# A change to a kernel

A Trainium2 kernel in raw Bass. Each change is traced through the code before it is run; then its result is given, and at the end why.

## The inputs

From the reference program:

~~~python
kernel_name = 'mk_lm_tower_d1_tok_ids1024_r4_b8a3a0'
~~~

The reference program's inputs, by name, type and shape:

~~~text
x: int32 [64, 128]
L0_tok_embedding: float32 [8000, 256]
L0_attn_W_in: float32 [256, 1024]
L0_attn_conv_w: float32 [512, 4]
L0_attn_conv_b: float32 [512]
L0_attn_W_xproj: float32 [512, 544]
L0_attn_W_dt: float32 [512, 512]
L0_attn_b_dt: float32 [512]
L0_attn_A_log: float32 [512, 16]
L0_attn_D: float32 [512]
L0_attn_W_out: float32 [512, 256]
L0_ffn_weight: float32 [256, 256]
L0_ffn_bias: float32 [256]
~~~

## The kernel

This version passes the check below. Parts that the changes do not touch are left out, as marked.

~~~python
import numpy as np
import concourse.bass as bass
from concourse import mybir
from contextlib import ExitStack
def mamba_fp6_tower(nc, ids, emb, w_in, conv_w, conv_b, w_bc3, w_xd_t, w_dt, b_dt, a_log, d_skip,
                    w_out, w_ffn, bias_ffn, spill, out):
    fp32 = mybir.dt.float32
    bf16 = mybir.dt.bfloat16
    i32 = mybir.dt.int32
    ALU = mybir.AluOpType
    ACT = mybir.ActivationFunctionType
    AX = mybir.AxisListType
    P = 128
    BATCH, L = out.shape[0], out.shape[1]
    DM = out.shape[2]
    VOCAB = emb.shape[0]
    KT = DM // P
    DT = w_in.shape[2] // (2 * P)
    DI = DT * P
    NS = a_log.shape[2]
    TAPS = conv_w.shape[2]
    NB = 4
    T = NB * L
    G = BATCH // NB
    BLK = 32
    NBLK = DM // BLK
# ... lines 27 to 29 left out
    PARTS = 3
    BC = 2 * NS
    ROUND = 1.5 * 2.0 ** 20
    EXPONENT = 0x7F800000
    DEC_RING, BX_RING, CH_RING, CB_RING = 2, 4, 2, 2
    LAG = 3
    ctx = ExitStack()
    with ctx:
        def sb(name, shape, dt=fp32):
            return ctx.enter_context(nc.sbuf_tensor(name, shape, dt))
        def pb(name, shape, dt=fp32):
            return ctx.enter_context(nc.psum_tensor(name, shape, dt))
        def sem(name):
            return ctx.enter_context(nc.semaphore(name))
        ids_sb = sb("ids_sb", [P, BATCH], i32)
        ids_now = sb("ids_now", [P, NB], i32)
        w_in_sb = sb("w_in_sb", [P, KT, 2 * DI])
        w_eff = sb("w_eff", [P, DT, DI])
        w_bc_sb = sb("w_bc_sb", [P, DT, PARTS * BC])
        w_out_sb = sb("w_out_sb", [P, DT, DM])
        w_ffn_t = sb("w_ffn_t", [P, KT, DM])
        conv_w_sb = sb("conv_w_sb", [P, DT, TAPS])
        conv_b_sb = sb("conv_b_sb", [P, DT])
# ... lines 53 to 59 stand in the diff
        ln_eps = sb("ln_eps", [P, NB])
        zero = sb("zero", [P, 1])
        held = sb("held", [P, 2])
        e = sb("e", [P, NB, DM])
        x_hat = sb("x_hat", [P, NB, DM])
        x_t = sb("x_t", [P, KT, T])
        cv = sb("cv", [P, DT, T])
        xc = sb("xc", [P, 2, DT, T])
        sz = sb("sz", [P, 2, DT, T])
        delta = sb("delta", [P, 2, DT, T])
        bc_parts = sb("bc_parts", [PARTS * BC, 2, T], bf16)
        bc_rest = sb("bc_rest", [PARTS * BC, T])
        dec = sb("dec", [P, DEC_RING, DT, T])
        bx = sb("bx", [P, BX_RING, DT, T])
        ch = sb("ch", [P, CH_RING, DT, T])
        cb = sb("cb", [P, CB_RING, T])
        yg = sb("yg", [P, DT, T])
        h = sb("h", [P, NB, DM])
        x2 = sb("x2", [P, NB, DM])
        v = sb("v", [P, NB, DM])
        c = sb("c", [P, NB, DM])
        xd_t = sb("xd_t", [P, KT, T])
# ... lines 82 to 92 left out
        y_ps = pb("y_ps", [P, DT, T])
        b_ps = pb("b_ps", [P, T])
        c_ps = pb("c_ps", [P, T])
        pj = [pb(f"pj{k}", [P, T]) for k in range(2)]
        w_xd_t_sb = bx[:, 0, :, :]
        w_dt_sb = bx[:, 1, :, :]
        wf = bx[:, 2, 0, 0:KT * DM].rearrange("p (a k) -> p a k", a=KT)
        wv = bx[:, 2, 1, 0:KT * DM].rearrange("p (a k) -> p a k", a=KT)
        wc = bx[:, 2, 2, 0:KT * DM].rearrange("p (a k) -> p a k", a=KT)
        loaded = sem("loaded")
        filled = sem("filled")
        consts_ready = sem("consts_ready")
        w_eff_ready = sem("w_eff_ready")
        w_eff_copied = sem("w_eff_copied")
        a_exp = sem("a_exp")
        wq = sem("wq")
# ... lines 109 to 114 stand in the diff
        out_stored = sem("out_stored")
        ln1_stats = sem("ln1_stats")
        ln1_mean = sem("ln1_mean")
        ln1_var = sem("ln1_var")
        ln1_rstd = sem("ln1_rstd")
        ln1_done = sem("ln1_done")
# ... lines 121 to 125 left out
        conv_done = sem("conv_done")
        xc_ready = sem("xc_ready")
        z_ready = sem("z_ready")
        sz_ready = sem("sz_ready")
        bc_ready = sem("bc_ready")
        part1 = sem("part1")
        rest1 = sem("rest1")
# ... lines 133 to 136 left out
        u_ready = sem("u_ready")
        u_used = sem("u_used")
# ... lines 139 to 141 left out
        b_bcast = sem("b_bcast")
        c_bcast = sem("c_bcast")
        c_copied = sem("c_copied")
# ... lines 145 to 153 stand in the diff
        ln2_stats = sem("ln2_stats")
        ln2_mean = sem("ln2_mean")
# ... lines 156 to 162 stand in the diff
        q_scaled = sem("q_scaled")
        q_exp = sem("q_exp")
        q_step = sem("q_step")
# ... lines 166 to 171 left out
        f_added = sem("f_added")
# ... lines 173 to 176 left out
        def over_dt(ap):
            return ap.unsqueeze(1).broadcast_to([P, DT, T])
        def over_blk(ap, n):
            return ap.unsqueeze(2).broadcast_to([P, n, BLK])
        def blocks(ap):
# ... lines 182 to 198 stand in the diff
                sp.dma_start(spill[g, :, :], e[:, :, :].rearrange("p b m -> p (b m)")).then_inc(spilled, 16)
            def load_residual(g, first):
                sp.wait_ge(spilled, 16 * (g + 1))
                if not first:
                    sp.wait_ge(out_stored, 16 * g)
                sp.dma_start(h[:, :, :].rearrange("p b m -> p (b m)"), spill[g, :, :]).then_inc(h_loaded, 16)
            def store_out(g):
                sp.wait_ge(f_added, 2 * (g + 1))
# ... lines 207 to 212 left out
            with sp.Fori(0, G - 3) as i:
# ... lines 214 to 216 left out
            load_residual(G - 2, False)
            store_out(G - 2)
            load_residual(G - 1, False)
            store_out(G - 1)
            sp.wait_ge(out_stored, 16 * G)
        @block.gpsimd
        def _(pool):
            pool.memset(ident[:, :], 0.0).then_inc(filled, 1)
            pool.memset(pick[:, :, :], 0.0).then_inc(filled, 1)
            pool.memset(dec[:, :, :, :].rearrange("p r d (b t) -> p (r d b) t", b=NB)[:, :, 0:1], 0.0)\
                .then_inc(consts_ready, 1)
# ... lines 228 to 233 stand in the diff
            for r in range(PARTS):
                if r:
                    pool.wait_ge(filled, 2 + r)
                pool.affine_select(out=pick[:, :, :], in_=pick[:, :, :], compare_op=ALU.not_equal, fill=1.0,
# ... lines 238 to 252 stand in the diff
                        out=e[:, j, :], out_offset=None, in_=emb,
                        in_offset=bass.IndirectOffsetOnAxis(ap=ids_now[:, j:j + 1], axis=0),
# ... lines 255 to 268 stand in the diff
                pool.tensor_tensor(rs2[:, :], ve2[:, :], neg_half[:, :], ALU.pow).then_inc(ln2_rstd, 1)
            def softplus_sum(g, q):
                pool.wait_ge(sp_ln, g + 1)
# ... lines 272 to 293 stand in the diff
                                   ALU.mult).then_inc(q_scaled, 1)
            def from_block_units(g):
# ... lines 296 to 337 stand in the diff
            act.mul(a_neg[:, :, :], a_neg[:, :, :], -1.0).then_inc(a_exp, 1)
            for k in range(DT):
                act.wait_ge(w_eff_ready, k + 1)
                act.copy(w_eff[:, k, :], y_ps[:, k, :]).then_inc(w_eff_copied, 1)
            act.wait_ge(w_ffn_turned, 1)
            act.copy(w_ffn_t[:, :, :], pj[0][:, 0:KT * DM].rearrange("p (a o) -> p a o", a=KT))\
# ... lines 344 to 350 stand in the diff
                act.wait_ge(xi_ready, DT * g + d + 1)
                if not first:
                    act.wait_ge(delta_ready, g)
                act.activation(cv[:, d, :], pj[d % 2][:, :], ACT.Identity, bias=conv_b_sb[:, d:d + 1],
                               scale=conv_w_sb[:, d, TAPS - 1:TAPS]).then_inc(tap_done, 1)
            def silu_z(g, d, q, old):
# ... lines 357 to 367 stand in the diff
                if old:
                    act.wait_ge(c_bcast, NS * (g - 1))
                act.copy(bc_parts[:, q, :], pj[0][0:PARTS * BC, :]).then_inc(part1, 1)
            def softplus_u(g, d, q, old):
                act.wait_ge(u_ready, DT * g + d + 1)
                if old:
                    act.wait_ge(decay_ready, NS * (g - 1))
                if d == 0:
                    act.wait_ge(xc_ready, g + 1)
                act.activation(delta[:, q, d, :], pj[(d + 1) % 2][:, :], ACT.Relu, bias=b_dt_sb[:, d:d + 1])
                act.activation(cv[:, d, :], pj[(d + 1) % 2][:, :], ACT.Abs, bias=b_dt_sb[:, d:d + 1])\
                    .then_inc(u_used, 1)
            def softplus_ln(g):
                act.wait_ge(u_used, DT * (g + 1))
                act.activation(cv[:, :, :], cv[:, :, :], ACT.Exp, scale=-1.0).then_inc(sp_exp, 1)
# ... lines 383 to 393 stand in the diff
                    act.wait_ge(delta_ready, g + 1)
                if not isinstance(s, int) or s >= DEC_RING:
                    act.wait_ge(scanned, s + 1 - DEC_RING)
                for d in range(DT):
                    last = act.activation(seq(dec[:, n % DEC_RING, d, :])[:, :, 1:L],
                                          seq(delta[:, q, d, :])[:, :, 1:L], ACT.Exp,
                                          scale=a_neg[:, d, n:n + 1])
                last.then_inc(decay_ready, 1)
            def copy_t2(g, k):
                act.wait_ge(t2_ready, KT * g + k + 1)
                act.copy(xd_t[:, k, :], pj[(k + 1) % 2][:, :]).then_inc(t2_copied, 1)
            for k in range(KT):
# ... lines 406 to 442 stand in the diff
            for k in range(KT):
                copy_t2(G - 1, k)
# ... lines 445 to 451 stand in the diff
                                     start=(j == 0), stop=(j == DT - 1))
                last.then_inc(w_eff_ready, 1)
            pe.wait_ge(wq, 8)
            for a in range(KT):
                for k in range(KT):
                    last = pe.transpose(pj[0][:, k * DM + a * P:k * DM + (a + 1) * P],
                                        wf[:, a, k * P:(k + 1) * P], ident[:, :])
            last.then_inc(w_ffn_turned, 1)
            pe.wait_ge(w_ffn_copied, 1)
            pe.wait_ge(w_eff_copied, DT)
            pe.wait_ge(filled, 2 + PARTS)
# ... lines 463 to 518 stand in the diff
                if not (isinstance(s, int) and s == 0):
# ... lines 520 to 536 stand in the diff
                    pe.wait_ge(gated, g + 1)
# ... lines 538 to 544 stand in the diff
                        last = pe.matmul(pj[k][:, j * DM:(j + 1) * DM], yg[:, d, t0:t0 + P], w_out_sb[:, d, :],
                                         start=(d == 0), stop=(d == DT - 1))
                last.then_inc(o_ready, 1)
            def turn_xd(g, k, proj):
# ... lines 549 to 555 stand in the diff
                    last = pe.transpose(pj[(k + 1) % 2][:, j * P:(j + 1) * P], x2[:, j, k * P:(k + 1) * P],
                                        ident[:, :])
                last.then_inc(t2_ready, 1)
# ... lines 559 to 617 stand in the diff
                turn_xd(G - 1, k, False)
            for k in range(2):
                project_ffn(G - 1, k)
# ... lines 621 to 627 stand in the diff
            dve.tensor_scalar(scale[:, 0:NW], amax[:, 0:NW], 1.0 / FP6_MAX, TINY, ALU.mult, ALU.max).then_inc(wq, 1)
            dve.wait_ge(wq, 2)
            dve.reciprocal(inv[:, 0:NW], scale[:, 0:NW]).then_inc(wq, 1)
            dve.wait_ge(wq, 3)
            dve.tensor_tensor(blocks(wv), blocks(wf), over_blk(inv[:, 0:NW], NW), ALU.mult).then_inc(wq, 1)
# ... lines 633 to 635 left out
            dve.tensor_scalar(wc, wc, 1.0, ROUND, ALU.max, ALU.mult).then_inc(wq, 1)
            dve.wait_ge(wq, 6)
            dve.tensor_tensor(wv, wv, wc, ALU.add).then_inc(q_up, 1)
            dve.wait_ge(q_up, 1)
            dve.tensor_tensor(wv, wv, wc, ALU.subtract).then_inc(wq, 1)
# ... lines 641 to 646 stand in the diff
                    dve.bn_stats(st[:, j, :], src[:, j, :]).then_inc(stats, 1)
                dve.wait_ge(stats, NB * (g + 1))
                dve.tensor_copy(held[:, 0:1], zero[:, 0:1])
                for j in range(NB):
                    dve.bn_aggr(mv[:, j, :], st[:, j, :]).then_inc(mean, 1)
            def ln_apply(dst, src, mv, rs, done):
                for j in range(NB):
                    dve.tensor_scalar(dst[:, j, :], src[:, j, :], mv[:, j, 0:1], rs[:, j:j + 1],
                                      ALU.subtract, ALU.mult).then_inc(done, 1)
            def ln1_a(g):
                ln_stats(g, e, st1, mv1, ln1_stats, ln1_mean, e_gathered, 16 * NB * (g + 1))
            def ln1_b(g, first):
                dve.wait_ge(ln1_rstd, g + 1)
                if not first:
                    dve.wait_ge(xt_ready, KT * g)
                ln_apply(x_hat, e, mv1, rs1, ln1_done)
            def convolve(g, d):
                dve.wait_ge(tap_done, DT * g + d + 1)
                for back in range(1, TAPS):
                    if back > 1:
                        dve.wait_ge(conv_step, 2 * (DT * g + d) + back - 1)
                    acc = seq(cv[:, d, :])[:, :, back:L]
                    dve.scalar_tensor_tensor(out=acc, in0=seq(pj[d % 2][:, :])[:, :, 0:L - back],
                                             scalar=conv_w_sb[:, d, TAPS - 1 - back:TAPS - back], in1=acc,
                                             op0=ALU.mult, op1=ALU.add)\
# ... lines 672 to 678 stand in the diff
                dve.wait_ge(rest1, g + 1)
                dve.tensor_copy(bc_parts[BC:2 * BC, q, :], bc_rest[BC:2 * BC, :]).then_inc(part2, 1)
                dve.tensor_copy(bc_parts[2 * BC:3 * BC, q, :], bc_rest[2 * BC:3 * BC, :]).then_inc(part2, 1)
                dve.wait_ge(part2, 2 * (g + 1))
                dve.tensor_tensor(bc_rest[2 * BC:3 * BC, :], bc_rest[2 * BC:3 * BC, :],
                                  bc_parts[2 * BC:3 * BC, q, :], ALU.subtract).then_inc(rest2, 1)
                dve.wait_ge(rest2, g + 1)
                dve.tensor_copy(bc_parts[2 * BC:3 * BC, q, :], bc_rest[2 * BC:3 * BC, :]).then_inc(part3, 1)
                dve.wait_ge(part3, g + 1)
                dve.sem_inc(parts_ready, 1)
            def times_b(g, n, q):
                s = NS * g + n
                if n == 0:
# ... lines 692 to 698 stand in the diff
                s = NS * g + n
                dve.wait_ge(decay_ready, s + 1)
                dve.wait_ge(bx_done, s + 1)
# ... lines 702 to 714 stand in the diff
                part = h[:, 2 * k:2 * k + 2, :]
                dve.tensor_tensor(part, pj[k][:, :].rearrange("p (j m) -> p j m", j=2), part, ALU.add)\
# ... lines 717 to 723 stand in the diff
                dve.wait_ge(ln2_done, NB * (g + 1))
                dve.tensor_reduce(amax[:, :], blocks(x2[:, :, :]), AX.X, ALU.max, apply_absolute_value=True)\
                    .then_inc(q_amax, 1)
                dve.wait_ge(q_amax, g + 1)
                dve.tensor_scalar(scale[:, :], amax[:, :], 1.0 / FP6_MAX, TINY, ALU.mult, ALU.max)\
# ... lines 729 to 731 left out
            def to_grid(g):
# ... lines 733 to 736 left out
                dve.tensor_scalar(c[:, :, :], c[:, :, :], 1.0, ROUND, ALU.max, ALU.mult).then_inc(q_step, 1)
                dve.wait_ge(q_step, g + 1)
                dve.tensor_tensor(v[:, :, :], v[:, :, :], c[:, :, :], ALU.add).then_inc(q_up, 1)
                dve.wait_ge(q_up, g + 2)
# ... lines 741 to 747 stand in the diff
            ln1_a(0)
            ln1_b(0, True)
            for d in range(DT):
                convolve(0, d)
            split_bc(0, 0)
            dve.wait_ge(w_eff_ready, DT)
            dve.wait_ge(w_ffn_turned, 1)
            def group(g, par, ffn, proj):
                for n in range(NS):
# ... lines 757 to 787 stand in the diff
            ln2_b(G - 1)
            block_scales(G - 1)
            to_grid(G - 1)
            for k in range(2):
                add_ffn(G - 1, k)
def kernel(**inputs):
    import concourse.bacc as bacc
    from concourse.bass_utils import run_bass_kernel_spmd
    P, PARTS = 128, 3
# ... lines 797 to 806 left out
    arrays = {
# ... lines 808 to 812 left out
        "w_bc3": rows(np.concatenate([wx[:, di:]] * PARTS, axis=1)),
# ... lines 814 to 820 left out
        "bias_ffn": a["L0_ffn_bias"],
# ... lines 822 to 830 left out
~~~

## The check

Each version is built for the chip and then run in the instruction-level simulator with its race detector on. The run must end, and the outputs must be finite and agree with the reference within bounds. A version can fail by a data race, a semaphore race, a deadlock, NaN or inf, wrong values, a read of memory that it has not written, or a refusal by the build. The simulator fills memory that was never written with NaN and refuses most reads of bytes that still belong to an earlier tile. The race detector takes semaphore waits and drains, with what follows from them, as order. Queue order serves between TensorE's matmuls and transposes, except in the row-tile case below; on another engine it does not order a compute instruction's write after an earlier compute instruction's read, whatever the distance. It also counts as data races, when nothing orders them, two engines on one PSUM bank and 32-partition quadrant, reads included; two matmuls from different row tiles of one tiling mode into one bank and quadrant; and two Pool instructions in which different Q7 cores both read or both write the same 16 partitions, the cores being counted from each operand's start partition. A wait on an engine's compute instruction covers its earlier compute instructions. Most reads of SBUF or PSUM bytes last written under another tensor's name are refused, padding included.

## Change 1, to the kernel above

~~~diff
--- before.py
+++ after.py
@@ -53,7 +53,9 @@
         b_dt_sb = sb("b_dt_sb", [P, DT])
         a_neg = sb("a_neg", [P, DT, NS])
         d_sb = sb("d_sb", [P, DT])
-        bias_sb = sb("bias_sb", [P, DM])
+        bias_sb = sb("bias_sb", [1, DM])
+        ones = sb("ones", [1, P])
+        d_diag = sb("d_diag", [P, DT, P])
         ident = sb("ident", [P, P])
         pick = sb("pick", [PARTS * BC, BC, P], bf16)
         neg_half = sb("neg_half", [P, NB])
@@ -109,6 +111,7 @@
         w_ffn_turned = sem("w_ffn_turned")
         w_ffn_copied = sem("w_ffn_copied")
         e_cleared = sem("e_cleared")
+        ids_taken = sem("ids_taken")
         e_gathered = sem("e_gathered")
         spilled = sem("spilled")
         h_loaded = sem("h_loaded")
@@ -145,9 +148,10 @@
         decay_ready = sem("decay_ready")
         bx_done = sem("bx_done")
         scanned = sem("scanned")
-        weighted = sem("weighted")
+        weighted_pool = sem("weighted_pool")
+        weighted_dve = sem("weighted_dve")
         y_summed = sem("y_summed")
-        y_read = sem("y_read")
+        d_ready = sem("d_ready")
         gated = sem("gated")
         o_ready = sem("o_ready")
         o_added = sem("o_added")
@@ -156,7 +160,6 @@
         ln2_var = sem("ln2_var")
         ln2_rstd = sem("ln2_rstd")
         ln2_done = sem("ln2_done")
-        h_biased = sem("h_biased")
         q_amax = sem("q_amax")
         q_scale = sem("q_scale")
         q_inv = sem("q_inv")
@@ -182,17 +185,31 @@
             return ap.rearrange("p a (k s) -> p (a k) s", s=BLK)
         def groups(eng, body):
             body(0, 0, False, True)
-            with eng.Fori(0, (G - 2) // 2) as i:
-                body(2 * i + 1, 1, True, True)
+            body(1, 1, True, True)
+            with eng.Fori(0, (G - 4) // 2) as i:
                 body(2 * i + 2, 0, True, True)
-            body(G - 1, (G - 1) % 2, True, False)
+                body(2 * i + 3, 1, True, True)
+            body(G - 2, 0, True, True)
+            body(G - 1, 1, True, False)
+        def later(g):
+            return not (isinstance(g, int) and g == 0)
+        def on_dve(n):
+            return n % 4 == 2
+        ON_DVE = sum(on_dve(n) for n in range(NS))
+        def dve_count(g, n):
+            return ON_DVE * g + sum(on_dve(m) for m in range(n + 1)) - sum(on_dve(m % NS) for m in range(n + 1, 0))
+        def pool_count(g, n):
+            return (NS - ON_DVE) * g + sum(not on_dve(m) for m in range(n + 1)) \
+                - sum(not on_dve(m % NS) for m in range(n + 1, 0))
+        def cb_slot(n):
+            return sum(not on_dve(m) for m in range(n)) % CB_RING
         @block.sync
         def _(sp):
             for dst, src in ((ids_sb[:, :], ids), (w_in_sb[:, :, :], w_in), (conv_w_sb[:, :, :], conv_w),
                              (conv_b_sb[:, :], conv_b), (w_xd_t_sb, w_xd_t), (w_dt_sb, w_dt),
                              (w_bc_sb[:, :, :], w_bc3), (b_dt_sb[:, :], b_dt), (a_neg[:, :, :], a_log),
                              (d_sb[:, :], d_skip), (w_out_sb[:, :, :], w_out), (wf, w_ffn),
-                             (bias_sb[:, :], bias_ffn.partition_broadcast(P))):
+                             (bias_sb[:, :], bias_ffn.unsqueeze(0))):
                 sp.dma_start(dst, src).then_inc(loaded, 16)
             def spill_rows(g):
                 sp.wait_ge(e_gathered, 16 * NB * (g + 1))
@@ -228,6 +245,7 @@
             pool.memset(neg_half[:, :], -0.5).then_inc(consts_ready, 1)
             pool.memset(ln_eps[:, :], LN_EPS).then_inc(consts_ready, 1)
             pool.memset(zero[:, :], 0.0).then_inc(consts_ready, 1)
+            pool.memset(ones[:, :], 1.0).then_inc(consts_ready, 1)
             pool.wait_ge(filled, 2)
             pool.affine_select(out=ident[:, :], in_=ident[:, :], compare_op=ALU.not_equal, fill=1.0, base=0,
                                pattern=[[-1, P]], channel_multiplier=1).then_inc(consts_ready, 1)
@@ -238,15 +256,14 @@
                                    base=-BC * r, pattern=[[-1, BC], [0, P]], channel_multiplier=1)\
                     .then_inc(filled, 1)
             pool.wait_ge(loaded, ALL_LOADED)
-            pool.wait_ge(consts_ready, 5)
-            def gather(g, first):
-                if not first:
-                    pool.wait_ge(ln1_done, NB * g)
-                    pool.wait_ge(spilled, 16 * g)
-                none = zero[:, 0:1].broadcast_to([P, NB * DM]).rearrange("p (b m) -> p b m", b=NB)
-                pool.tensor_tensor(e[:, :, :], none, none, ALU.add).then_inc(e_cleared, 1)
-                pool.tensor_copy(ids_now[:, :], ids_sb[:, bass.ds(g * NB, NB)]).then_inc(e_cleared, 1)
-                pool.wait_ge(e_cleared, 2 * (g + 1))
+            pool.wait_ge(consts_ready, 6)
+            def gather(g):
+                if later(g):
+                    pool.wait_ge(e_gathered, 16 * NB * g)
+                pool.tensor_tensor(held[:, 1:2], zero[:, 0:1], zero[:, 0:1], ALU.add)
+                pool.tensor_copy(ids_now[:, :], ids_sb[:, bass.ds(g * NB, NB)]).then_inc(ids_taken, 1)
+                pool.wait_ge(ids_taken, g + 1)
+                pool.wait_ge(e_cleared, g + 1)
                 pool.tensor_tensor(held[:, 1:2], zero[:, 0:1], zero[:, 0:1], ALU.add)
                 for j in range(NB):
                     pool.indirect_dma_start(
@@ -255,14 +272,14 @@
                         bounds_check=VOCAB - 1, oob_is_err=False).then_inc(e_gathered, 16)
             def ln1(g):
                 pool.wait_ge(ln1_mean, NB * (g + 1))
-                if not (isinstance(g, int) and g == 0):
+                if later(g):
                     pool.wait_ge(ln1_done, NB * g)
                 pool.tensor_tensor(ve1[:, :], mv1[:, :, 1], ln_eps[:, :], ALU.add).then_inc(ln1_var, 1)
                 pool.wait_ge(ln1_var, g + 1)
                 pool.tensor_tensor(rs1[:, :], ve1[:, :], neg_half[:, :], ALU.pow).then_inc(ln1_rstd, 1)
             def ln2(g):
                 pool.wait_ge(ln2_mean, NB * (g + 1))
-                if not (isinstance(g, int) and g == 0):
+                if later(g):
                     pool.wait_ge(ln2_done, NB * g)
                 pool.tensor_tensor(ve2[:, :], mv2[:, :, 1], ln_eps[:, :], ALU.add).then_inc(ln2_var, 1)
                 pool.wait_ge(ln2_var, g + 1)
@@ -272,22 +289,14 @@
                 pool.wait_ge(u_used, DT * (g + 1))
                 pool.tensor_tensor(delta[:, q, :, :], delta[:, q, :, :], cv[:, :, :], ALU.add)\
                     .then_inc(delta_ready, 1)
-            def weight(g, n):
+            def times_c(g, n):
                 s = NS * g + n
                 pool.wait_ge(scanned, s + 1)
-                pool.wait_ge(c_copied, s + 1)
+                pool.wait_ge(c_copied, pool_count(g, n))
                 if not isinstance(s, int) or s >= CH_RING:
                     pool.wait_ge(y_summed, s + 1 - CH_RING)
                 pool.tensor_tensor(ch[:, n % CH_RING, :, :], bx[:, n % BX_RING, :, :],
-                                   over_dt(cb[:, n % CB_RING, :]), ALU.mult).then_inc(weighted, 1)
-            def gate(g, q):
-                pool.wait_ge(y_read, DT * (g + 1))
-                pool.wait_ge(sz_ready, DT * (g + 1))
-                pool.tensor_tensor(yg[:, :, :], yg[:, :, :], sz[:, q, :, :], ALU.mult).then_inc(gated, 1)
-            def bias_residual(g):
-                pool.wait_ge(ln2_done, NB * (g + 1))
-                pool.tensor_tensor(h[:, :, :], h[:, :, :], bias_sb[:, :].unsqueeze(1).broadcast_to([P, NB, DM]),
-                                   ALU.add).then_inc(h_biased, 1)
+                                   over_dt(cb[:, cb_slot(n), :]), ALU.mult).then_inc(weighted_pool, 1)
             def to_block_units(g):
                 pool.wait_ge(q_inv, g + 1)
                 pool.tensor_tensor(blocks(v[:, :, :]), blocks(x2[:, :, :]), over_blk(inv[:, :], NB * NBLK),
@@ -296,42 +305,40 @@
                 pool.wait_ge(q_grid, g + 1)
                 pool.tensor_tensor(blocks(x2[:, :, :]), blocks(v[:, :, :]), over_blk(scale[:, :], NB * NBLK),
                                    ALU.mult).then_inc(xd_ready, 1)
-            gather(0, True)
+            gather(0)
             ln1(0)
-            gather(1, False)
+            gather(1)
             softplus_sum(0, 0)
             def group(g, par, ffn, proj):
                 for n in range(NS):
-                    weight(g, n)
+                    if not on_dve(n):
+                        times_c(g, n)
                     if proj and n == 0:
                         ln1(g + 1)
-                    if ffn and n == 2:
-                        gate(g - 1, 1 - par)
                     if proj and n == 4 and not (isinstance(g, int) and g + 2 >= G):
-                        gather(g + 2, False)
-                    if ffn and n == 5:
+                        gather(g + 2)
+                    if ffn and n == 6:
                         ln2(g - 1)
-                    if ffn and n == 7:
-                        bias_residual(g - 1)
+                    if ffn and n == 8:
                         to_block_units(g - 1)
                     if ffn and n == 9:
                         from_block_units(g - 1)
-                    if proj and n == NS - 2:
+                    if proj and n == 12:
                         softplus_sum(g + 1, 1 - par)
-            group(0, 0, False, True)
-            with pool.Fori(0, (G - 4) // 2) as i:
-                group(2 * i + 1, 1, True, True)
-                group(2 * i + 2, 0, True, True)
-            group(G - 3, 1, True, True)
-            group(G - 2, 0, True, True)
-            group(G - 1, 1, True, False)
-            gate(G - 1, 1)
+            groups(pool, group)
             ln2(G - 1)
-            bias_residual(G - 1)
             to_block_units(G - 1)
             from_block_units(G - 1)
         @block.scalar
         def _(act):
+            def clear_rows(g):
+                if later(g):
+                    act.wait_ge(ln1_done, NB * g)
+                    act.wait_ge(spilled, 16 * g)
+                act.copy(e[:, :, :].rearrange("p b m -> p (b m)"), zero[:, 0:1].broadcast_to([P, NB * DM]))\
+                    .then_inc(e_cleared, 1)
+            act.wait_ge(consts_ready, 6)
+            clear_rows(0)
             act.wait_ge(loaded, ALL_LOADED)
             act.activation(a_neg[:, :, :], a_neg[:, :, :], ACT.Exp).then_inc(a_exp, 1)
             act.wait_ge(a_exp, 1)
@@ -344,7 +351,7 @@
                 .then_inc(w_ffn_copied, 1)
             def copy_xt(g, k):
                 act.wait_ge(xt_ready, KT * g + k + 1)
-                if not (isinstance(g, int) and g == 0):
+                if later(g):
                     act.wait_ge(z_ready, DT * g)
                 act.copy(x_t[:, k, :], pj[k][:, :]).then_inc(xt_copied, 1)
             def last_tap(g, d, first):
@@ -357,11 +364,11 @@
                 act.wait_ge(z_ready, DT * g + d + 1)
                 if old:
                     act.wait_ge(gated, g - 1)
-                act.activation(sz[:, q, d, :], pj[d % 2][:, :], ACT.Silu).then_inc(sz_ready, 1)
+                act.activation(sz[:, q, d, :], pj[(d + 1) % 2][:, :], ACT.Silu).then_inc(sz_ready, 1)
             def silu_x(g, q, old):
                 act.wait_ge(conv_done, DT * (g + 1))
                 if old:
-                    act.wait_ge(y_read, DT * (g - 1))
+                    act.wait_ge(y_summed, NS * (g - 1))
                 act.activation(xc[:, q, :, :], cv[:, :, :], ACT.Silu).then_inc(xc_ready, 1)
             def first_part(g, q, old):
                 act.wait_ge(bc_ready, g + 1)
@@ -383,11 +390,10 @@
                 act.wait_ge(sp_exp, g + 1)
                 act.activation(cv[:, :, :], cv[:, :, :], ACT.Ln, bias=1.0).then_inc(sp_ln, 1)
             def copy_c(g, n):
-                s = NS * g + n
-                act.wait_ge(c_bcast, s + 1)
-                if not isinstance(s, int) or s >= CB_RING:
-                    act.wait_ge(weighted, s + 1 - CB_RING)
-                act.copy(cb[:, n % CB_RING, :], c_ps[:, :]).then_inc(c_copied, 1)
+                act.wait_ge(c_bcast, NS * g + n + 1)
+                if later(g) or pool_count(g, n) > CB_RING:
+                    act.wait_ge(weighted_pool, pool_count(g, n) - CB_RING)
+                act.copy(cb[:, cb_slot(n), :], c_ps[:, :]).then_inc(c_copied, 1)
             def decays(g, n, q):
                 s = NS * g + n
                 if n == 0:
@@ -406,37 +412,41 @@
                 copy_xt(0, k)
             for d in range(DT):
                 last_tap(0, d, True)
-            for d in range(DT):
-                silu_z(0, d, 0, False)
+            clear_rows(1)
             silu_x(0, 0, False)
             first_part(0, 0, False)
             for d in range(DT):
                 softplus_u(0, d, 0, False)
             softplus_ln(0)
-            act.wait_ge(consts_ready, 5)
+            for d in range(DT):
+                silu_z(0, d, 0, False)
             act.wait_ge(a_exp, 2)
             def group(g, par, ffn, proj):
                 q, old = 1 - par, ffn
                 for n in range(NS):
-                    copy_c(g, n)
                     decays(g, n, par)
+                    if not on_dve(n):
+                        copy_c(g, n)
                     if proj and n == 2:
                         for k in range(KT):
                             copy_xt(g + 1, k)
-                    if proj and n in (3, 6):
-                        last_tap(g + 1, 0 if n == 3 else 2, False)
-                        last_tap(g + 1, 1 if n == 3 else 3, False)
-                    if proj and n == 8:
+                    if proj and n == 3:
                         for d in range(DT):
-                            silu_z(g + 1, d, q, old)
+                            last_tap(g + 1, d, False)
+                        if not (isinstance(g, int) and g + 2 >= G):
+                            clear_rows(g + 2)
+                    if proj and n == 5:
                         silu_x(g + 1, q, old)
-                    if proj and n == 9:
+                    if proj and n == 6:
                         first_part(g + 1, q, old)
-                    if proj and n in (10, 11, 12, 13):
-                        softplus_u(g + 1, n - 10, q, old)
-                    if proj and n == 13:
+                    if proj and n in (7, 8, 9, 10):
+                        softplus_u(g + 1, n - 7, q, old)
+                    if proj and n == 10:
                         softplus_ln(g + 1)
-                    if ffn and n == 14:
+                    if proj and n in (11, 12):
+                        silu_z(g + 1, 2 * (n - 11), q, old)
+                        silu_z(g + 1, 2 * (n - 11) + 1, q, old)
+                    if ffn and n == 13:
                         for k in range(KT):
                             copy_t2(g - 1, k)
             groups(act, group)
@@ -445,7 +455,7 @@
         @block.tensor
         def _(pe):
             pe.wait_ge(loaded, ALL_LOADED)
-            pe.wait_ge(consts_ready, 5)
+            pe.wait_ge(consts_ready, 6)
             for k in range(DT):
                 for j in range(DT):
                     last = pe.matmul(y_ps[:, k, :], w_xd_t_sb[:, j, k * P:(k + 1) * P], w_dt_sb[:, j, :],
@@ -463,56 +473,52 @@
             def turn_x(g, k, ffn):
                 if k == 0:
                     pe.wait_ge(ln1_done, NB * (g + 1))
-                if not (isinstance(g, int) and g == 0):
-                    pe.wait_ge(u_used, DT * g)
-                if ffn:
-                    pe.wait_ge(f_added, 2 * g - 4)
+                if later(g):
+                    pe.wait_ge(sz_ready, DT * g)
+                if ffn and not (isinstance(g, int) and g <= 2):
+                    pe.wait_ge(f_added, 2 * (g - 2))
                 for j in range(NB):
                     last = pe.transpose(pj[k][:, j * P:(j + 1) * P], x_hat[:, j, k * P:(k + 1) * P], ident[:, :])
                 last.then_inc(xt_ready, 1)
-            def project_x(g, d, ffn):
+            def project_x(g, d):
                 if d < 2:
                     pe.wait_ge(xt_copied, KT * (g + 1))
                 else:
                     pe.wait_ge(conv_done, DT * g + d - 1)
-                    if ffn:
-                        pe.wait_ge(o_added, 2 * (g - 2) + d - 1)
                 for k in range(KT):
                     last = pe.matmul(pj[d % 2][:, :], w_in_sb[:, k, d * P:(d + 1) * P], x_t[:, k, :],
                                      start=(k == 0), stop=(k == KT - 1))
                 last.then_inc(xi_ready, 1)
+            def project_bc(g, q, ffn):
+                pe.wait_ge(xc_ready, g + 1)
+                if ffn:
+                    pe.wait_ge(o_added, 2 * (g - 2) + 1)
+                for k in range(DT):
+                    last = pe.matmul(pj[0][0:PARTS * BC, :], w_bc_sb[:, k, :], xc[:, q, k, :],
+                                     start=(k == 0), stop=(k == DT - 1))
+                last.then_inc(bc_ready, 1)
+            def project_u(g, d, q, ffn):
+                if d == 0 and ffn:
+                    pe.wait_ge(o_added, 2 * (g - 2) + 2)
+                if d == 1:
+                    pe.wait_ge(part1, g + 1)
+                    pe.wait_ge(rest1, g + 1)
+                if d > 1:
+                    pe.wait_ge(u_used, DT * g + d - 1)
+                for k in range(DT):
+                    last = pe.matmul(pj[(d + 1) % 2][:, :], w_eff[:, k, d * P:(d + 1) * P],
+                                     xc[:, q, k, :], start=(k == 0), stop=(k == DT - 1))
+                last.then_inc(u_ready, 1)
             def project_z(g, d):
                 if d < 2:
-                    pe.wait_ge(conv_done, DT * g + d + 3)
+                    pe.wait_ge(u_used, DT * g + d + 3)
                 else:
                     pe.wait_ge(sz_ready, DT * g + d - 1)
                 for k in range(KT):
-                    last = pe.matmul(pj[d % 2][:, :], w_in_sb[:, k, DI + d * P:DI + (d + 1) * P], x_t[:, k, :],
-                                     start=(k == 0), stop=(k == KT - 1))
+                    last = pe.matmul(pj[(d + 1) % 2][:, :], w_in_sb[:, k, DI + d * P:DI + (d + 1) * P],
+                                     x_t[:, k, :], start=(k == 0), stop=(k == KT - 1))
                 last.then_inc(z_ready, 1)
-            def project_bc(g):
-                pe.wait_ge(sz_ready, DT * g + 3)
-                pe.wait_ge(xc_ready, g + 1)
-                for k in range(DT):
-                    last = pe.matmul(pj[0][0:PARTS * BC, :], w_bc_sb[:, k, :], xc[:, g_par(g), k, :],
-                                     start=(k == 0), stop=(k == DT - 1))
-                last.then_inc(bc_ready, 1)
-            parity = [0]
-            def g_par(g):
-                return parity[0]
-            def project_u(g, d):
-                if d == 0:
-                    pe.wait_ge(sz_ready, DT * (g + 1))
-                elif d == 1:
-                    pe.wait_ge(part1, g + 1)
-                    pe.wait_ge(rest1, g + 1)
-                else:
-                    pe.wait_ge(u_used, DT * g + d - 1)
-                for k in range(DT):
-                    last = pe.matmul(pj[(d + 1) % 2][:, :], w_eff[:, k, d * P:(d + 1) * P],
-                                     xc[:, g_par(g), k, :], start=(k == 0), stop=(k == DT - 1))
-                last.then_inc(u_ready, 1)
-            def broadcast(g, n, q):
+            def broadcast_b(g, n, q):
                 s = NS * g + n
                 if n == 0:
                     pe.wait_ge(parts_ready, g + 1)
@@ -520,17 +526,27 @@
                     pe.wait_ge(bx_done, s)
                 pe.matmul(b_ps[:, :], pick[:, n, :], bc_parts[:, q, :], start=True, stop=True)\
                     .then_inc(b_bcast, 1)
-                if not (isinstance(s, int) and s == 0):
-                    pe.wait_ge(c_copied, s)
+            def broadcast_c(g, n, q):
+                if n or later(g):
+                    if on_dve((n - 1) % NS):
+                        pe.wait_ge(weighted_dve, dve_count(g, n - 1))
+                    else:
+                        pe.wait_ge(c_copied, pool_count(g, n - 1))
                 pe.matmul(c_ps[:, :], pick[:, NS + n, :], bc_parts[:, q, :], start=True, stop=True)\
                     .then_inc(c_bcast, 1)
-            def sum_state(g, n):
-                pe.wait_ge(weighted, NS * g + n + 1)
-                if n == 0 and not (isinstance(g, int) and g == 0):
-                    pe.wait_ge(y_read, DT * g)
+            def sum_state(g, n, q):
+                if n == 0:
+                    if later(g):
+                        pe.wait_ge(gated, g)
+                    for d in range(DT):
+                        pe.matmul(y_ps[:, d, :], d_diag[:, d, :], xc[:, q, d, :], start=True, stop=False)
+                if on_dve(n):
+                    pe.wait_ge(weighted_dve, dve_count(g, n))
+                else:
+                    pe.wait_ge(weighted_pool, pool_count(g, n))
                 for d in range(DT):
                     last = pe.matmul(y_ps[:, d, :], ident[:, :], ch[:, n % CH_RING, d, :],
-                                     start=(n == 0), stop=(n == NS - 1))
+                                     start=False, stop=(n == NS - 1))
                 last.then_inc(y_summed, 1)
             def project_out(g, k, last_group):
                 if k == 0:
@@ -538,7 +554,7 @@
                 if last_group:
                     pe.wait_ge(f_added, 2 * g)
                 else:
-                    pe.wait_ge(conv_done, DT * (g + 2) + k + 1)
+                    pe.wait_ge(conv_done, DT * (g + 2) + k + 3)
                 for j in range(2):
                     for d in range(DT):
                         t0 = (2 * k + j) * P
@@ -549,7 +565,7 @@
                 if k == 0:
                     pe.wait_ge(xd_ready, g + 1)
                 if proj:
-                    pe.wait_ge(u_used, DT * (g + 2) + 3 + k)
+                    pe.wait_ge(sz_ready, DT * (g + 2) + 3 + k)
                 else:
                     pe.wait_ge(o_added, 2 * (g + 1))
                 for j in range(NB):
@@ -559,59 +575,59 @@
             def project_ffn(g, k):
                 pe.wait_ge(t2_copied, KT * (g + 1))
                 for j in range(2):
+                    t0 = (2 * k + j) * P
+                    into = pj[(k + 1) % 2][:, j * DM:(j + 1) * DM]
+                    pe.matmul(into, ones[:, :], bias_sb[:, :], start=True, stop=False)
                     for a in range(KT):
-                        t0 = (2 * k + j) * P
-                        last = pe.matmul(pj[(k + 1) % 2][:, j * DM:(j + 1) * DM], xd_t[:, a, t0:t0 + P],
-                                         w_ffn_t[:, a, :], start=(a == 0), stop=(a == KT - 1))
+                        last = pe.matmul(into, xd_t[:, a, t0:t0 + P], w_ffn_t[:, a, :],
+                                         start=False, stop=(a == KT - 1))
                 last.then_inc(f_ready, 1)
-            parity[0] = 0
             for k in range(KT):
                 turn_x(0, k, False)
             for d in range(DT):
-                project_x(0, d, False)
+                project_x(0, d)
+            project_bc(0, 0, False)
+            for d in range(DT):
+                project_u(0, d, 0, False)
             for d in range(DT):
                 project_z(0, d)
-            project_bc(0)
-            for d in range(DT):
-                project_u(0, d)
+            pe.wait_ge(d_ready, DT)
             def group(g, par, ffn, proj):
+                q = 1 - par
                 for n in range(NS):
-                    broadcast(g, n, par)
+                    broadcast_b(g, n, par)
                     if n >= LAG:
-                        sum_state(g, n - LAG)
+                        sum_state(g, n - LAG, par)
                     elif ffn:
-                        sum_state(g - 1, NS - LAG + n)
-                    parity[0] = 1 - par
+                        sum_state(g - 1, NS - LAG + n, q)
                     if proj and n == 2:
                         for k in range(KT):
                             turn_x(g + 1, k, ffn)
+                        project_x(g + 1, 0)
                     if proj and n == 3:
-                        project_x(g + 1, 0, ffn)
-                        project_x(g + 1, 1, ffn)
+                        project_x(g + 1, 1)
+                        project_x(g + 1, 2)
+                    if proj and n == 4:
+                        project_x(g + 1, 3)
                     if ffn and n in (4, 5):
                         project_out(g - 1, n - 4, not proj)
                     if proj and n == 6:
-                        project_x(g + 1, 2, ffn)
-                        project_x(g + 1, 3, ffn)
-                    if proj and n == 7:
-                        project_z(g + 1, 0)
-                        project_z(g + 1, 1)
-                    if proj and n == 8:
-                        project_z(g + 1, 2)
-                        project_z(g + 1, 3)
-                    if proj and n == 9:
-                        project_bc(g + 1)
-                    if proj and n in (10, 11, 12, 13):
-                        project_u(g + 1, n - 10)
-                    if ffn and n == 14:
+                        project_bc(g + 1, q, ffn)
+                    if proj and n in (7, 8, 9, 10):
+                        project_u(g + 1, n - 7, q, ffn)
+                    if proj and n in (11, 12):
+                        project_z(g + 1, 2 * (n - 11))
+                        project_z(g + 1, 2 * (n - 11) + 1)
+                    if ffn and n == 13:
                         for k in range(KT):
                             turn_xd(g - 1, k, proj)
-                    if ffn and n == 15:
+                    if ffn and n == 14:
                         for k in range(2):
                             project_ffn(g - 1, k)
+                    broadcast_c(g, n, par)
             groups(pe, group)
             for n in range(NS - LAG, NS):
-                sum_state(G - 1, n)
+                sum_state(G - 1, n, 1)
             for k in range(2):
                 project_out(G - 1, k, True)
             for k in range(KT):
@@ -621,7 +637,7 @@
         @block.vector
         def _(dve):
             dve.wait_ge(loaded, ALL_LOADED)
-            dve.wait_ge(consts_ready, 5)
+            dve.wait_ge(consts_ready, 6)
             NW = KT * NBLK
             dve.tensor_reduce(amax[:, 0:NW], blocks(wf), AX.X, ALU.max, apply_absolute_value=True).then_inc(wq, 1)
             dve.wait_ge(wq, 1)
@@ -641,6 +657,9 @@
             dve.wait_ge(wq, 7)
             dve.tensor_tensor(blocks(wf), blocks(wv), over_blk(scale[:, 0:NW], NW), ALU.mult).then_inc(wq, 1)
             dve.wait_ge(wq, 8)
+            for d in range(DT):
+                dve.tensor_scalar(d_diag[:, d, :], ident[:, :], d_sb[:, d:d + 1], None, ALU.mult)\
+                    .then_inc(d_ready, 1)
             def ln_stats(g, src, st, mv, stats, mean, arrived, count):
                 dve.wait_ge(arrived, count)
                 for j in range(NB):
@@ -672,7 +691,7 @@
                         .then_inc(conv_step if back < TAPS - 1 else conv_done, 1)
             def split_bc(g, q):
                 dve.wait_ge(part1, g + 1)
-                if not (isinstance(g, int) and g == 0):
+                if later(g):
                     dve.wait_ge(part3, g)
                 dve.tensor_tensor(bc_rest[:, :], pj[0][0:PARTS * BC, :], bc_parts[:, q, :], ALU.subtract)\
                     .then_inc(rest1, 1)
@@ -692,7 +711,10 @@
                     dve.wait_ge(xc_ready, g + 1)
                 dve.wait_ge(b_bcast, s + 1)
                 if not isinstance(s, int) or s >= BX_RING:
-                    dve.wait_ge(weighted, s + 1 - BX_RING)
+                    if on_dve((n - BX_RING) % NS):
+                        dve.wait_ge(weighted_dve, dve_count(g, n - BX_RING))
+                    else:
+                        dve.wait_ge(weighted_pool, pool_count(g, n - BX_RING))
                 dve.tensor_tensor(bx[:, n % BX_RING, :, :], xc[:, q, :, :], over_dt(b_ps[:, :]), ALU.mult)\
                     .then_inc(bx_done, 1)
             def scan(g, n):
@@ -702,13 +724,20 @@
                 flat = bx[:, n % BX_RING, :, :].rearrange("p d t -> p (d t)")
                 dve.tensor_tensor_scan(flat, dec[:, n % DEC_RING, :, :].rearrange("p d t -> p (d t)"), flat,
                                        0.0, ALU.mult, ALU.add).then_inc(scanned, 1)
-            def read_y(g, q):
+            def times_c(g, n):
+                s = NS * g + n
+                dve.wait_ge(scanned, s + 1)
+                dve.wait_ge(c_bcast, s + 1)
+                if not isinstance(s, int) or s >= CH_RING:
+                    dve.wait_ge(y_summed, s + 1 - CH_RING)
+                dve.tensor_tensor(ch[:, n % CH_RING, :, :], bx[:, n % BX_RING, :, :], over_dt(c_ps[:, :]),
+                                  ALU.mult).then_inc(weighted_dve, 1)
+            def gate(g, q):
                 dve.wait_ge(y_summed, NS * (g + 1))
-                if not (isinstance(g, int) and g == 0):
+                dve.wait_ge(sz_ready, DT * (g + 1))
+                if later(g):
                     dve.wait_ge(o_ready, 2 * g)
-                for d in range(DT):
-                    dve.scalar_tensor_tensor(out=yg[:, d, :], in0=xc[:, q, d, :], scalar=d_sb[:, d:d + 1],
-                                             in1=y_ps[:, d, :], op0=ALU.mult, op1=ALU.add).then_inc(y_read, 1)
+                dve.tensor_tensor(yg[:, :, :], y_ps[:, :, :], sz[:, q, :, :], ALU.mult).then_inc(gated, 1)
             def add_out(g, k):
                 dve.wait_ge(o_ready, 2 * g + k + 1)
                 dve.wait_ge(h_loaded, 16 * (g + 1))
@@ -717,7 +746,7 @@
                     .then_inc(o_added, 1)
             def ln2_b(g):
                 dve.wait_ge(ln2_rstd, g + 1)
-                if not (isinstance(g, int) and g == 0):
+                if later(g):
                     dve.wait_ge(t2_ready, KT * g)
                 ln_apply(x2, h, mv2, rs2, ln2_done)
             def block_scales(g):
@@ -741,7 +770,6 @@
                 dve.tensor_tensor(v[:, :, :], v[:, :, :], c[:, :, :], ALU.subtract).then_inc(q_grid, 1)
             def add_ffn(g, k):
                 dve.wait_ge(f_ready, 2 * g + k + 1)
-                dve.wait_ge(h_biased, g + 1)
                 part = h[:, 2 * k:2 * k + 2, :]
                 dve.tensor_tensor(part, pj[(k + 1) % 2][:, :].rearrange("p (j m) -> p j m", j=2), part, ALU.add)\
                     .then_inc(f_added, 1)
@@ -757,31 +785,35 @@
                     times_b(g, n, par)
                     if n:
                         scan(g, n - 1)
+                        if on_dve(n - 1):
+                            times_c(g, n - 1)
                     if proj and n == 0:
                         ln1_a(g + 1)
                     if proj and n == 1:
                         ln1_b(g + 1, False)
                     if ffn and n == 2:
-                        read_y(g - 1, 1 - par)
-                    if proj and n in (3, 4, 6, 7):
-                        convolve(g + 1, n - 3 if n < 5 else n - 4)
-                    if ffn and n in (4, 5):
-                        add_out(g - 1, n - 4)
+                        gate(g - 1, 1 - par)
+                    if proj and n in (3, 4):
+                        convolve(g + 1, 2 * (n - 3))
+                        convolve(g + 1, 2 * (n - 3) + 1)
                     if ffn and n == 5:
+                        add_out(g - 1, 0)
+                    if ffn and n == 6:
+                        add_out(g - 1, 1)
                         ln_stats(g - 1, h, st2, mv2, ln2_stats, ln2_mean, o_added, 2 * g)
-                    if ffn and n == 6:
+                    if ffn and n == 7:
                         ln2_b(g - 1)
                         block_scales(g - 1)
-                    if ffn and n == 8:
+                    if proj and n == 7:
+                        split_bc(g + 1, 1 - par)
+                    if ffn and n == 9:
                         to_grid(g - 1)
-                    if proj and n == 9:
-                        split_bc(g + 1, 1 - par)
                     if ffn and n == 15:
                         for k in range(2):
                             add_ffn(g - 1, k)
                 scan(g, NS - 1)
             groups(dve, group)
-            read_y(G - 1, 1)
+            gate(G - 1, 1)
             for k in range(2):
                 add_out(G - 1, k)
             ln_stats(G - 1, h, st2, mv2, ln2_stats, ln2_mean, o_added, 2 * G)
~~~

### Trace

1. The hunks in order.
- Buffers: `bias_sb` becomes [1, DM]; `ones` and `d_diag` are new.
- Semaphores: `ids_taken`, `weighted_pool`, `weighted_dve` and `d_ready` come in; `weighted`, `y_read` and `h_biased` go.
- `groups` peels bodies 0, 1, G-2 and G-1. Helpers `later`, `on_dve`, `dve_count`, `pool_count` and `cb_slot` are new. The bias DMA loads one row.
- Pool: a sixth `consts_ready` increment; `gather` no longer clears `e`; `weight` becomes `times_c` for the non-DVE states; `gate` and `bias_residual` leave.
- Act: `clear_rows` is new; `silu_z` moves to the other `pj` bank and to n = 11, 12; `copy_c` comes after `decays` and only for non-DVE states; all four `last_tap` calls stand at n == 3.
- PE: `broadcast` splits, with `broadcast_c` at the end of each iteration; the D skip goes through `d_diag` into `y_ps`; the bias goes through `ones` into `pj`; projections are rescheduled.
- DVE: `d_diag` is built, `times_c` serves some states, `gate` reads `y_ps`, and `convolve` runs in pairs at n = 3, 4.

2. Do the counters agree? `on_dve` holds for n = 2, 6, 10, 14 when NS = 16, the value the schedule's n == 15 implies. ON_DVE is then 4, with 12 Pool states per group. `dve_count(g, -4)` subtracts m = -3, -2, -1, of which only 14 is on DVE, giving 4g-1. Counting directly, states 0 to 12 hold three DVE ones, 4(g-1)+3 = 4g-1. `pool_count(g, -4)` is 12g-2, and directly 12(g-1)+10, the same. Twelve Pool states per group is even, so `cb_slot` keeps alternating over two slots across a group edge.

3. Are the `ch` and `bx` rings safe with two writers? Both forms of `times_c` wait `y_summed >= s + 1 - CH_RING`, so PE has read the slot. `times_b` picks the semaphore of whichever engine read state n-4. In group 0 the bx slots alias weights, but DVE first waits `w_eff_ready` and `w_ffn_turned`. These orders are explicit semaphore waits.

4. Are new bytes written before being read? `ones` is memset by Pool and counted in `consts_ready`, for which PE waits 6. `d_diag` is written by DVE after its own `consts_ready` wait, and PE has `pe.wait_ge(d_ready, DT)`. `bias_sb` comes under ALL_LOADED. For e(0), Act waits consts, copies zero and increments `e_cleared`, and the gather waits g+1 = 1. For e(1), `clear_rows` waits `ln1_done` 4 and `spilled` 16. DVE `gate` and `times_c` each take one PSUM and one SBUF input, which the Trainium skill's PSUM page allows.

5. Prelude on `pj`. `project_bc(0)` waits `xc_ready` 1, which follows `conv_done` 4, so both banks are free. `project_u` d=0 uses pj[1]; d=1 uses pj[0] after `part1` and `rest1`. `project_z` 0 uses pj[1] after `u_used` 3, and z1 uses pj[0] after `u_used` 4. Then z2 and z3 wait `sz_ready` 1 and 2. Every engine can reach its group 0.

6. Group 0, n = 0 and 1. PE: `broadcast_b(0,0)`, then `broadcast_c(0,0)`, making `c_bcast` 1. Act: `decays(0,0)`, then `copy_c(0,0)` waits 1. At n = 1 PE's `broadcast_c` waits `c_copied` 1 and brings `c_bcast` to 2. DVE scans state 0, Pool weights it and runs `ln1(1)`, and DVE runs `ln1_b(1)`. Nothing is stuck.

7. Group 0, n = 2. PE turns x for group 1, needing `ln1_done` 8 and `sz_ready` 4, both reached. Then `project_x(1, 0)` waits `xt_copied` 2·KT. Act at n = 2 skips `copy_c`, since state 2 is on DVE, and does `copy_xt(1, k)`. Does that Act work depend on this iteration's `broadcast_c`? It does not: `decays(0,2)` needs only `scanned` 1. PE then issues `broadcast_c(0,2)`, and `c_bcast` is 3. DVE's `times_c(0,2)` comes in its iteration 3 and can use it.

8. Group 0, n = 3. PE runs `broadcast_b(0,3)` and `sum_state(0,0)`, then `project_x(1,1)` with no conv wait, then `project_x(1,2)`. For d = 2 the line is `pe.wait_ge(conv_done, DT * g + d - 1)`: with g = 1 and DT = 4, conv_done >= 5. The prelude left it at 4. Only after this does the iteration reach `broadcast_c(g, n, par)`, the fourth `c_bcast` increment.

9. Who raises `conv_done` to 5? DVE's `convolve(1, 0)` at n = 3, behind `dve.wait_ge(tap_done, DT * g + d + 1)` = 5. The prelude left `tap_done` at 4, so the fifth must come from Act's `last_tap(1, 0)`. Act's n = 3 order is `decays(0,3)`, then `if not on_dve(n): copy_c(g, n)`, then the taps. State 3 is not on DVE (3 % 4 = 3), so `copy_c(0,3)` runs first with `act.wait_ge(c_bcast, NS * g + n + 1)` = 4.

10. Can anything break the ring? `c_bcast` has one increment in `broadcast_c`, and only calls 0, 1 and 2 have been issued. PE holds at `conv_done` 5, DVE at `tap_done` 5, Act at `c_bcast` 4. Each engine's instruction stream cannot pass its own wait, and the skill page on TensorE limits its reordering to LDWEIGHTS pulled ahead of matmuls, with MATMULs in program order. The group bodies of Act and PE around these lines are printed in full, so no unseen line fits between. The cycle depends on no timing.

11. Do the later iterations share the pattern? At n = 6 `project_bc` waits `xc_ready` from Act's n = 5, and z0 and z1 at n = 11 need u_used from Act's n = 9 and 10. z2 and z3 at n = 12 need `sz_ready` from Act's n = 11. All of these producers sit an iteration ahead, so the fault is confined to n = 3. The new `project_ffn` bias matmuls come in group 1 and are never reached.

12. Weighing. Counters, rings, first writes and prelude bank uses close. The three-engine wait cycle PE → DVE → Act → PE in group 0, n = 3, occurs on every schedule and before group 0 can finish. No earlier race or uninitialised read was found. The forecast is a deadlock.

Verdict before the run: it deadlocks (chance of passing: 3 in 100).

### Result

The version deadlocked.

~~~text
DeadlockException: Deadlock detected!
simulate(): machine quiescent with 46 timeline(s) still parked — deadlock:
  core 0 I-205: parked on SemWait { wait: SyncWait { sync_type: semaphore, id: 146, ant_name: Some("scanned"), wait_mode: sem_ge_imm, wait_value: Some(4), wait_reg: None }, receive_overhead_ns: 8 }
  core 0 I-2190: parked on SemWait { wait: SyncWait { sync_type: semaphore, id: 125, ant_name: Some("conv_done"), wait_mode: sem_ge_imm, wait_value: Some(5), wait_reg: None }, receive_overhead_ns: 29 }
  core 0 I-3937: parked on SemWait { wait: SyncWait { sync_type: semaphore, id: 123, ant_name: Some("tap_done"), wait_mode: sem_ge_imm, wait_value: Some(5), wait_reg: None }, receive_overhead_ns: 7 }
[cut]
~~~

## Trying a fix

Steps 8 to 10 found it: I-2190 is PE's `project_x(1, 2)` at `conv_done` 5, I-3937 DVE's `convolve(1, 0)` at `tap_done` 5, I-205 Pool's `times_c(0, 3)` at `scanned` 4. Act's `c_bcast` wait is likely in the cut. `project_x(g + 1, 2)` belongs after `broadcast_c(g, 3)`.

~~~diff
--- before.py
+++ after.py
@@ -607,6 +607,6 @@
                     if proj and n == 3:
                         project_x(g + 1, 1)
+                    if proj and n == 4:
                         project_x(g + 1, 2)
-                    if proj and n == 4:
                         project_x(g + 1, 3)
                     if ffn and n in (4, 5):
~~~

PE now issues `broadcast_c(g, 3)` before waiting for `conv_done`, so Act copies state 3 and feeds the taps. At n = 4 `broadcast_b` and `sum_state` need only work from earlier iterations, and taps 2 and 3 follow. Bank order stays: `project_out` still waits for the convolutions. The main risk is a race or value fault hidden in later code, such as the one-row bias matmul. Chance of passing: 84 in 100.

The patched version passed the check.

The run confirms that moving `project_x(g + 1, 2)` to n == 4 ends the deadlock and that no fault behind it fails the check, the one-row bias matmul included; the patched version was not run on a chip. This is a cure: no wait is dropped or added. It gives up only the n == 3 place of that projection. Moving `broadcast_c` ahead of the projections, after `sum_state`, would also break the cycle.

## Why change 1 failed

The rule is the code's own waits and per-engine order. They cannot be satisfied on any timing, so a chip would hang too; the Trainium skill's page on debugging hangs names unsatisfiable semaphore waits as a cause.

Before the change, the single `broadcast` stood at the head of PE's iteration and issued the C matmul before any projection, so Act's copy never depended on a later wait in that iteration.

The trace in hindsight. Steps 8 to 10 decided the forecast, and they hold; the `conv_done` and `tap_done` values are confirmed by the message, while the `c_bcast` value rests on the code. Step 11's claim that the later iterations are free of the cycle was not reached by the failing run; the patched version keeps the bc, u and z schedule there and ran to the end. The trace named no second fault, and none showed. NS = 16 and DT = 4 follow from the printed input shapes of `L0_attn_A_log` and `L0_attn_W_in`; the message's `conv_done` value agrees with DT = 4.

To carry over. When a producer such as a broadcast is moved later in an engine's program order, or a wait is moved ahead of it, check each wait that newly stands ahead of the producer, following it through the other engines' program order to see whether it needs that same producer.
